# A change to a kernel

A Trainium2 kernel in Tile for eight cores. Each change is traced through the code before it is run; then its result is given, and at the end why.

## The inputs

From the reference program:

~~~python
kernel_name = 'mk_recurrent_d1_jaxref_r4_b42087'
~~~

The reference program's inputs, by name, type and shape, before any split over the cores:

~~~text
L0_attn_hidden_states: bfloat16 [4, 512, 1024]
L0_attn_Wq: bfloat16 [1024, 1024]
L0_attn_Wk: bfloat16 [1024, 1024]
L0_attn_Wv: bfloat16 [1024, 1024]
L0_attn_Wo: bfloat16 [1024, 1024]
L0_ffn_weight: bfloat16 [1024, 1024]
L0_ffn_bias: bfloat16 [1024]
L0_ffn_gate_w: bfloat16 [8, 1024]
L0_ffn_in_channel_scale: bfloat16 [8, 1024]
L0_ffn_out_channel_scale: bfloat16 [8, 1024]
~~~

## The kernel

This version passes the check below.

~~~python
from contextlib import ExitStack
import numpy as np
import ml_dtypes
import concourse.bass as bass
import concourse.tile as tile
from concourse import mybir
from concourse.libnrt import (
    PhysicalAddress,
    get_dma_mask_from_physical,
    logical_to_physical_core_id,
)
BF = mybir.dt.bfloat16
F32 = mybir.dt.float32
ACT = mybir.ActivationFunctionType
ALU = mybir.AluOpType
AX = mybir.AxisListType
POOL = mybir.EngineType.Pool
SP = mybir.EngineType.SP
def input_shard_spec():
    batch = ("core_a", "core_b")
    return {
        "L0_attn_hidden_states": (batch, None, None),
        "L0_attn_Wq": (None, "hbm"),
        "L0_attn_Wk": (None, "hbm"),
        "L0_attn_Wv": (None, "hbm"),
        "L0_attn_Wo": (None, "hbm"),
        "L0_ffn_weight": ("hbm", None),
        "L0_ffn_bias": ("hbm",),
        "L0_ffn_out_channel_scale": (None, "hbm"),
    }
def _tables():
    inv = 1.0 / 10000.0 ** (np.arange(0, 64, 2, dtype=np.float32) / 64)
    ang = np.arange(512, dtype=np.float32)[None, :] * inv[:, None].astype(np.float32)
    cs = np.stack([np.cos(ang), np.sin(ang)], axis=1)
    return np.tile(cs, (4, 1, 1)).astype(ml_dtypes.bfloat16)
def kernel(tc: tile.TileContext, ins: dict, outs: list) -> None:
    nc = tc.nc
    out = outs[0]
    x = ins["L0_attn_hidden_states"]
    cs_dram = nc.inline_tensor(_tables(), name="rot_tables")
    id_dram = nc.inline_tensor(np.eye(128, dtype=ml_dtypes.bfloat16), name="ident128")
    with ExitStack() as st:
        cst = st.enter_context(tc.sbuf_pool(name="cst", bufs=1))
        wk = st.enter_context(tc.sbuf_pool(name="wk", bufs=2))
        pmm = st.enter_context(tc.psum_pool(name="pmm", bufs=2))
        ps_ = st.enter_context(tc.psum_pool(name="ps", bufs=4))
        pt_ = st.enter_context(tc.psum_pool(name="pt", bufs=2))
        peerT = [cst.tile([128, 4, 128], BF, name=f"peerT{q}") for q in range(4)]
        pieces = [(0, 0, 512), (1, 0, 512), (2, 0, 512), (3, 0, 256), (3, 256, 256)]
        gath = [cst.tile([128, 8, n], BF, name=f"gath{i}") for i, (_, _, n) in enumerate(pieces)]
        x_sb = [cst.tile([128, 1024], BF, name=f"x{t}") for t in range(4)]
        Wv = cst.tile([128, 8, 512], BF, name="Wv")
        Wq = cst.tile([128, 8, 512], BF, name="Wq")
        Wk = cst.tile([128, 8, 512], BF, name="Wk")
        Wo_own = cst.tile([128, 4, 512], BF, name="Wo_own")
        Wo_peer = cst.tile([128, 4, 512], BF, name="Wo_peer")
        wt = cst.tile([128, 4, 1024], BF, name="wt")
        gate = cst.tile([8, 1024], BF, name="gate")
        ics4 = cst.tile([128, 1024], BF, name="ics4")
        ocs4 = cst.tile([128, 512], BF, name="ocs4")
        bias_b = cst.tile([128, 512], BF, name="bias_b")
        cs = cst.tile([128, 2, 512], BF, name="cs")
        ident = cst.tile([128, 128], BF, name="ident")
        warm = cst.tile([128, 1], F32, name="warm")
        nc.vector.memset(warm[:], 0.0)
        mhalf = cst.tile([128, 1], F32, name="mhalf")
        nc.vector.memset(mhalf[:], -0.5)
        nc.scalar.activation(warm[:], warm[:], ACT.Exp)
        wz = cst.tile([128, 512], BF, name="wz")
        nc.vector.memset(wz[:], 0.0)
        wps = pmm.tile([128, 512], F32, name="mm")
        for i in range(11):
            nc.tensor.matmul(wps[:], lhsT=wz[:, 0:128], rhs=wz[:], start=True, stop=True)
        def wview(w):
            return w[:, :].rearrange("(k p) c -> p k c", p=128)
        for t in range(4):
            nc.sync.dma_start(x_sb[t][:], x[0, t * 128:(t + 1) * 128, :])
        nc.scalar.dma_start(ident[:], id_dram[:, :])
        nc.scalar.dma_start(gate[:], ins["L0_ffn_gate_w"][:, :])
        for hh in range(2):
            nc.sync.dma_start(Wv[:, hh * 4:hh * 4 + 4, :], wview(ins["L0_attn_Wv"])[:, hh * 4:hh * 4 + 4, :])
        nc.sync.dma_start(Wk[:], wview(ins["L0_attn_Wk"]))
        nc.sync.dma_start(cs[:], cs_dram[:, :, :])
        nc.sync.dma_start(Wq[:], wview(ins["L0_attn_Wq"]))
        for r in range(4):
            nc.sync.dma_start(ics4[32 * r:32 * r + 8, :], ins["L0_ffn_in_channel_scale"][:, :])
            nc.sync.dma_start(ocs4[32 * r:32 * r + 8, :], ins["L0_ffn_out_channel_scale"][:, :])
        nc.sync.dma_start(wt[:], ins["L0_ffn_weight"][:, :].rearrange("(i p) k -> p i k", p=128))
        nc.sync.dma_start(bias_b[:], ins["L0_ffn_bias"][:].rearrange("(a c) -> a c", a=1).broadcast_to([128, 512]))
        pid = nc.sync.partition_id()
        half = nc.sync.snap(pid % 2)
        wo = ins["L0_attn_Wo"]
        nc.sync.dma_start(Wo_own[:], wo[bass.ds(half * 512, 512), :].rearrange("(k p) c -> p k c", p=128))
        nc.sync.dma_start(Wo_peer[:], wo[bass.ds(512 - half * 512, 512), :].rearrange("(k p) c -> p k c", p=128))
        flags = cst.tile([128, 8, 1], F32, name="flags")
        shared = [t[:] for t in peerT] + [t[:] for t in gath] + [flags[:]]
        scope = ExitStack()
        cc = scope.enter_context(tc.collective(replica_groups=[list(range(8))], shared_outs=shared, sems=10))
        vaug = [cst.tile([128, 8, 65], BF, name=f"vaug{t}") for t in range(4)]
        for t in range(4):
            nc.gpsimd.memset(vaug[t][:, :, 64:65], 1.0)
        rtp = cst.tile([128, 4, 4, 32], BF, name="rtp")
        nc.gpsimd.memset(rtp[:], 0.0)
        st.enter_context(tc.manual_schedule(engines={mybir.EngineType.PE}))
        xnT = cst.tile([128, 8, 512], BF, name="xnT")
        xns = {}
        mvs = {}
        def stats(t):
            rs = cst.tile([128, 1], F32, name=f"rs{t}")
            mv = cst.tile([128, 2], F32, name=f"mv{t}")
            if t == 1:
                junk = wk.tile([128, 1024], BF, name="t2")
                nm = cst.tile([128, 1], F32, name="nm")
                nc.scalar.activation(junk[:], x_sb[t][:], ACT.Copy, accum_out=mv[:, 0:1])
                nc.scalar.mul(nm[:], mv[:, 0:1], -1.0 / 1024)
                nc.scalar.activation(junk[:], x_sb[t][:], ACT.Square, bias=nm[:], accum_out=mv[:, 1:2])
                nc.gpsimd.tensor_scalar(rs[:], mv[:, 1:2], 1.0 / 1024, 1e-5, op0=ALU.mult, op1=ALU.add)
                mean = (nm[:], ALU.add)
            else:
                stt = cst.tile([128, 2, 6], F32, name=f"stt{t}")
                nc.vector.bn_stats(stt[:, 0, :], x_sb[t][:, 0:512])
                yield
                nc.vector.bn_stats(stt[:, 1, :], x_sb[t][:, 512:1024])
                nc.vector.bn_aggr(mv[:], stt[:])
                nc.gpsimd.tensor_scalar(rs[:], mv[:, 1:2], 1e-5, None, op0=ALU.add)
                mean = (mv[:, 0:1], ALU.subtract)
            nc.gpsimd.tensor_tensor(rs[:], rs[:], mhalf[:], op=ALU.pow)
            mvs[t] = (mean, rs)
            yield
        def norm(t):
            (mean, op), rs = mvs[t]
            xn = wk.tile([128, 1024], BF, name="raw" if t < 2 else "t1")
            nc.vector.tensor_scalar(xn[:], x_sb[t][:], mean, rs[:], op0=op, op1=ALU.mult)
            xns[t] = xn
        def trans(t):
            pst = ps_.tile([128, 8, 128], BF, name="s")
            for k in range(8):
                nc.tensor.transpose(pst[:, k, :], xns[t][:, k * 128:(k + 1) * 128], ident[:])
            if t < 2:
                nc.scalar.copy(xnT[:, :, t * 128:(t + 1) * 128], pst[:])
            elif t == 2:
                nc.vector.tensor_copy(xnT[:, :, t * 128:(t + 1) * 128], pst[:])
            else:
                nc.vector.tensor_copy(xnT[:, 0:4, t * 128:(t + 1) * 128], pst[:, 0:4, :])
                nc.scalar.copy(xnT[:, 4:8, t * 128:(t + 1) * 128], pst[:, 4:8, :])
        gT = cst.tile([128, 8, 8], BF, name="gT")
        def gate_trans():
            pst = pt_.tile([128, 8, 8], BF, name="t")
            for k in range(8):
                nc.tensor.transpose(pst[:, k, :], gate[:, k * 128:(k + 1) * 128], ident[0:8, 0:8])
            nc.scalar.copy(gT[:], pst[:])
        vmm = {}
        def vproj(t, eng, ks=range(8)):
            if t not in vmm:
                vmm[t] = pmm.tile([128, 512], F32, name="mm")
            mm = vmm[t]
            for k in ks:
                nc.tensor.matmul(mm[:], lhsT=xnT[:, k, t * 128:(t + 1) * 128], rhs=Wv[:, k, :], start=(k == 0), stop=(k == 7))
            if ks[-1] == 7:
                src = mm[:].rearrange("p (h d) -> p h d", d=64)
                if eng == "act":
                    nc.scalar.copy(vaug[t][:, :, 0:64], src)
                else:
                    nc.vector.tensor_copy(vaug[t][:, :, 0:64], src)
        rT4 = cst.tile([128, 512], BF, name="rT4")
        def router_logits():
            lg = pt_.tile([128, 4, 8], F32, name="t")
            for t in range(4):
                for k in range(8):
                    nc.tensor.matmul(lg[:, t, :], lhsT=xnT[:, k, t * 128:(t + 1) * 128], rhs=gT[:, k, :], start=(k == 0), stop=(k == 7))
            mx = cst.tile([128, 4], F32, name="mx")
            nc.vector.tensor_reduce(mx[:], lg[:], axis=AX.X, op=ALU.max)
            ex = cst.tile([128, 4, 8], F32, name="ex")
            nc.vector.tensor_tensor(ex[:], lg[:], mx[:].unsqueeze(2).broadcast_to([128, 4, 8]), op=ALU.subtract)
            nc.scalar.activation(ex[:], ex[:], ACT.Exp)
            sm = cst.tile([128, 4], F32, name="sm")
            nc.vector.tensor_reduce(sm[:], ex[:], axis=AX.X, op=ALU.add)
            nc.vector.reciprocal(sm[:], sm[:])
            nc.vector.tensor_tensor(ex[:], ex[:], sm[:].unsqueeze(2).broadcast_to([128, 4, 8]), op=ALU.mult)
            nc.gpsimd.tensor_copy(rtp[:, :, :, 0:8], ex[:].unsqueeze(2).broadcast_to([128, 4, 4, 8]))
        def router_trans():
            prt = pt_.tile([128, 512], BF, name="t")
            for t in range(4):
                nc.tensor.transpose(prt[:, t * 128:(t + 1) * 128], rtp[:, t, :, :].rearrange("p r e -> p (r e)"), ident[:])
            nc.vector.tensor_copy(rT4[:], prt[:])
        rot = {}
        PT = {}
        raws = {}
        def proj(nm, W, g, e):
            if e == 0:
                raws[nm, g] = wk.tile([128, 2, 512], BF, name="raw")
            raw = raws[nm, g]
            mm = pmm.tile([128, 512], F32, name="mm")
            for k in range(8):
                nc.tensor.matmul(mm[:], lhsT=W[:, k, g * 256 + e:(g + 1) * 256:2], rhs=xnT[:, k, :], start=(k == 0), stop=(k == 7))
            nc.scalar.copy(raw[:, e, :], mm[:])
            if e == 1:
                t1 = wk.tile([128, 2, 512], BF, name="t1")
                t2 = wk.tile([128, 2, 512], BF, name="t2")
                nc.vector.tensor_tensor(t1[:], raw[:], cs[:, 0:1, :].broadcast_to([128, 2, 512]), op=ALU.mult)
                nc.vector.tensor_tensor(t2[:], raw[:], cs[:, 1:2, :].broadcast_to([128, 2, 512]), op=ALU.mult)
                r = cst.tile([128, 2, 512], BF, name=f"rot_{nm}{g}")
                for e_ in range(2):
                    nc.vector.tensor_tensor(r[:, e_, :], t1[:, e_, :], t2[:, 1 - e_, :], op=ALU.add)
                rot[nm, g] = r
        def scores(g, kt):
            N = 512 - kt * 128
            P = cst.tile([128, 4, N], BF, name=f"P{g}{kt}")
            PT[g, kt] = P
            sp = [ps_.tile([128, 512], F32, name="s") for _ in range(4)]
            for e in range(2):
                for h in range(4):
                    rows = slice(32 * h, 32 * h + 32)
                    nc.tensor.matmul(
                        sp[h][:, 0:N],
                        lhsT=rot["k", g][rows, e, kt * 128:(kt + 1) * 128],
                        rhs=rot["q", g][rows, e, kt * 128:512],
                        start=(e == 0), stop=(e == 1), tile_position=(32 * h, 0),
                    )
            for h in range(4):
                nc.scalar.activation(P[:, h, :], sp[h][:, 0:N], ACT.Exp, scale=0.125)
            nc.gpsimd.affine_select(
                P[:, :, 0:128], P[:, :, 0:128], pattern=[[0, 4], [1, 128]],
                compare_op=ALU.is_ge, fill=0.0, base=0, channel_multiplier=-1,
            )
        wbT = cst.tile([128, 8, 512], BF, name="wbT")
        def wsign(i):
            nc.scalar.activation(wt[:, i, :], wt[:, i, :], ACT.Sign)
        def wtrans(i):
            pst = pt_.tile([128, 8, 128], BF, name="t")
            for k in range(8):
                nc.tensor.transpose(pst[:, k, :], wt[:, i, k * 128:(k + 1) * 128], ident[:])
            nc.vector.tensor_copy(wbT[:, :, i * 128:(i + 1) * 128], pst[:])
        xs = cst.tile([128, 8, 512], BF, name="xs")
        def in_scale(q):
            pi = [ps_.tile([128, 512], F32, name="s") for _ in range(4)]
            for r in range(4):
                k = q * 4 + r
                rows = slice(32 * r, 32 * r + 8)
                nc.tensor.matmul(pi[r][:], lhsT=ics4[rows, k * 128:(k + 1) * 128], rhs=rT4[rows, :], start=True, stop=True, tile_position=(32 * r, 0))
            for r in range(4):
                k = q * 4 + r
                if r % 2:
                    nc.scalar.copy(xs[:, k, :], pi[r][:])
                    nc.gpsimd.tensor_tensor(xs[:, k, :], xs[:, k, :], xnT[:, k, :], op=ALU.mult)
                else:
                    nc.vector.tensor_tensor(xs[:, k, :], pi[r][:], xnT[:, k, :], op=ALU.mult)
        osc = cst.tile([128, 4, 512], BF, name="osc")
        def out_scale():
            po = [ps_.tile([128, 512], F32, name="s") for _ in range(4)]
            for t in range(4):
                rows = slice(32 * t, 32 * t + 8)
                nc.tensor.matmul(po[t][:], lhsT=rT4[rows, t * 128:(t + 1) * 128], rhs=ocs4[rows, :], start=True, stop=True, tile_position=(32 * t, 0))
            for t in range(4):
                nc.scalar.copy(osc[:, t, :], po[t][:])
        zz = {}
        fmm = {}
        def ffn(t, c0=0, n=512, ks=range(8)):
            if t not in zz:
                zz[t] = cst.tile([128, 512], F32, name=f"z{t}")
            if (t, c0) not in fmm:
                fmm[t, c0] = pmm.tile([128, 512], F32, name="mm")
            mm = fmm[t, c0]
            for k in ks:
                nc.tensor.matmul(mm[:, 0:n], lhsT=xs[:, k, t * 128:(t + 1) * 128], rhs=wbT[:, k, c0:c0 + n], start=(k == 0), stop=(k == 7))
            if ks[-1] != 7:
                return
            u = wk.tile([128, 512], BF, name="u")
            nc.vector.tensor_tensor(u[:, 0:n], mm[:, 0:n], osc[:, t, c0:c0 + n], op=ALU.mult)
            nc.vector.tensor_tensor(u[:, 0:n], u[:, 0:n], bias_b[:, c0:c0 + n], op=ALU.add)
            th = wk.tile([128, 512], F32, name="th")
            nc.scalar.activation(th[:, 0:n], u[:, 0:n], ACT.Tanh, scale=0.5)
            nc.vector.scalar_tensor_tensor(zz[t][:, c0:c0 + n], th[:, 0:n], 1.0, u[:, 0:n], op0=ALU.add, op1=ALU.mult)
        ats = {}
        aT = [cst.tile([128, 4, 128], BF, name=f"aT{t}") for t in range(4)]
        rc = cst.tile([128, 4, 8, 1], F32, name="rc")
        def av(t, g):
            if t not in ats:
                ats[t] = cst.tile([128, 8, 64], BF, name=f"at{t}")
            at = ats[t]
            pa = pt_.tile([128, 4, 65], F32, name="t")
            for h in range(4):
                for kt in range(t + 1):
                    o = (t - kt) * 128
                    nc.tensor.matmul(pa[:, h, :], lhsT=PT[g, kt][:, h, o:o + 128], rhs=vaug[kt][:, g * 4 + h, :], start=(kt == 0), stop=(kt == t))
            r = rc[:, t, g * 4:g * 4 + 4, :]
            nc.vector.reciprocal(r, pa[:, :, 64:65])
            nc.vector.tensor_tensor(at[:, g * 4:(g + 1) * 4, :], pa[:, :, 0:64], r.broadcast_to([128, 4, 64]), op=ALU.mult)
        def at_trans(t):
            pst = pt_.tile([128, 4, 128], BF, name="t")
            flat = ats[t][:].rearrange("p h d -> p (h d)")
            for i in range(4):
                nc.tensor.transpose(pst[:, i, :], flat[:, i * 128:(i + 1) * 128], ident[:])
            nc.scalar.copy(aT[t][:], pst[:])
        def swap(cc, t):
            for arm in tc.SwitchCoreId([POOL], n=256):
                n4 = arm.node_id_4
                me = arm.pa.phys
                ph = logical_to_physical_core_id(arm.logical ^ 1, n4)
                tgt = PhysicalAddress.from_phys(ph, node_id=n4)
                mask = get_dma_mask_from_physical(me, ph)
                assert mask == 0xFFFF
                cc.remote_dma(
                    peerT[t][:], aT[t][:], remote_sem=cc.sems[t],
                    pid=tgt.pnc, routing_id=tgt.rid, dma_engine_mask=mask,
                )
            cc.wait_inc(cc.sems[t], 16, acquire=[peerT[t][:]])
        off = nc.vector.snap(nc.vector.partition_id() % 2 * 512)
        def oproj(i):
            t, c0, n = pieces[i]
            mm = pmm.tile([128, 512], F32, name="mm")
            for k in range(4):
                nc.tensor.matmul(mm[:, 0:n], lhsT=aT[t][:, k, :], rhs=Wo_own[:, k, c0:c0 + n], start=(k == 0), stop=False)
            for k in range(4):
                nc.tensor.matmul(mm[:, 0:n], lhsT=peerT[t][:, k, :], rhs=Wo_peer[:, k, c0:c0 + n], start=False, stop=(k == 3))
            y = wk.tile([128, 512], BF, name="y")
            nc.vector.scalar_tensor_tensor(y[:, 0:n], mm[:, 0:n], 0.5, zz[t][:, c0:c0 + n], op0=ALU.mult, op1=ALU.mult)
            nc.vector.tensor_tensor(gath[i][:, 0, :], y[:, 0:n], x_sb[t][:, bass.ds(off + c0, n)], op=ALU.add)
        def send(cc, i):
            t, c0, n = pieces[i]
            for arm in tc.SwitchCoreId([POOL, SP], n=256):
                lg_ = arm.logical
                rank = lg_ % 8
                n4 = arm.node_id_4
                base = lg_ - rank
                me = arm.pa.phys
                ph = logical_to_physical_core_id(base, n4)
                tgt = PhysicalAddress.from_phys(ph, node_id=n4)
                if rank:
                    cc.remote_dma(
                        gath[i][:, rank, :], gath[i][:, 0, :], remote_sem=cc.sems[4 + i],
                        pid=tgt.pnc, routing_id=tgt.rid,
                        dma_engine_mask=get_dma_mask_from_physical(me, ph),
                    )
                else:
                    total = sum(
                        bin(get_dma_mask_from_physical(logical_to_physical_core_id(base + r, n4), ph)).count("1")
                        for r in range(1, 8)
                    )
                    cc.wait_inc(cc.sems[4 + i], total, acquire=[gath[i][:, 1:8, :]])
                    if n == 512:
                        nc.sync.dma_start(
                            out[:, t * 128:(t + 1) * 128, :].rearrange("b p c -> p b c"),
                            gath[i][:].rearrange("p (b h) c -> p b (h c)", b=4),
                        )
                    else:
                        for h in range(2):
                            nc.sync.dma_start(
                                out[:, t * 128:(t + 1) * 128, h * 512 + c0:h * 512 + c0 + n].rearrange("b p c -> p b c"),
                                gath[i][:, h:8:2, :],
                            )
        def exact_attention(t):
            n = (t + 1) * 128
            at = ats[t]
            for g in range(2):
                for h in range(4):
                    rows = slice(32 * h, 32 * h + 32)
                    sp = ps_.tile([128, 512], F32, name="s")
                    for e in range(2):
                        nc.tensor.matmul(
                            sp[:, 0:n], lhsT=rot["q", g][rows, e, t * 128:n], rhs=rot["k", g][rows, e, 0:n],
                            start=(e == 0), stop=(e == 1), tile_position=(32 * h, 0),
                        )
                    sl = wk.tile([128, 512], F32, name="th")
                    nc.vector.tensor_copy(sl[:, 0:n], sp[:, 0:n])
                    nc.gpsimd.affine_select(
                        sl[:, t * 128:n], sl[:, t * 128:n], pattern=[[-1, 128]],
                        compare_op=ALU.is_ge, fill=-1e9, base=0, channel_multiplier=1,
                    )
                    m_ = wk.tile([128, 1], F32, name="m_")
                    nc.vector.tensor_reduce(m_[:], sl[:, 0:n], axis=AX.X, op=ALU.max)
                    nc.vector.tensor_scalar(m_[:], m_[:], -0.125, None, op0=ALU.mult)
                    p_ = wk.tile([128, 512], BF, name="p_")
                    nc.scalar.activation(p_[:, 0:n], sl[:, 0:n], ACT.Exp, scale=0.125, bias=m_[:])
                    pst = pt_.tile([128, 4, 128], BF, name="t")
                    for kt in range(t + 1):
                        nc.tensor.transpose(pst[:, kt, :], p_[:, kt * 128:(kt + 1) * 128], ident[:])
                    pT = wk.tile([128, 4, 128], BF, name="pT")
                    nc.vector.tensor_copy(pT[:, 0:t + 1, :], pst[:, 0:t + 1, :])
                    pa = pt_.tile([128, 65], F32, name="t")
                    for kt in range(t + 1):
                        nc.tensor.matmul(pa[:], lhsT=pT[:, kt, :], rhs=vaug[kt][:, g * 4 + h, :], start=(kt == 0), stop=(kt == t))
                    d_ = wk.tile([128, 1], F32, name="d_")
                    nc.vector.reciprocal(d_[:], pa[:, 64:65])
                    nc.vector.tensor_scalar(at[:, g * 4 + h, :], pa[:, 0:64], d_[:], None, op0=ALU.mult)
        ones = cst.tile([128, 1], F32, name="ones")
        nc.vector.memset(ones[:], 1.0)
        def check(cc):
            ok = cst.tile([128, 32], F32, name="ok")
            mine = cst.tile([128, 1], F32, name="mine")
            r = rc[:].rearrange("p t h o -> p (t h o)")
            nc.vector.tensor_scalar(ok[:], r, 1e-25, None, op0=ALU.is_ge)
            nc.vector.scalar_tensor_tensor(ok[:], r, 1e25, ok[:], op0=ALU.is_le, op1=ALU.mult)
            nc.vector.tensor_reduce(mine[:], ok[:], axis=AX.X, op=ALU.min)
            cc.remote_dma_broadcast_einops(flags[:], mine[:], remote_sem=cc.sems[9], repeat="R p f -> S p R f")
            cc.wait_inc(cc.sems[9], 16, acquire=[flags[:]])
        vi = cst.tile([1, 1], mybir.dt.int32, name="vi")
        def verdict():
            mn = cst.tile([128, 1], F32, name="mn")
            nc.vector.tensor_reduce(mn[:], flags[:].rearrange("p r o -> p (r o)"), axis=AX.X, op=ALU.min)
            ps = pt_.tile([1, 1], F32, name="t")
            nc.tensor.matmul(ps[:], lhsT=ones[:], rhs=mn[:], start=True, stop=True)
            nc.vector.tensor_copy(vi[:], ps[:])
        with tc.manual_schedule(engines={mybir.EngineType.DVE, POOL}):
            st_ = [stats(t) for t in range(4)]
            next(st_[0])
            next(st_[0])
            next(st_[2])
            norm(0)
            next(st_[1])
            next(st_[2])
            next(st_[3])
            norm(1)
            next(st_[3])
            norm(2)
            norm(3)
        trans(0)
        vproj(0, "act", range(4))
        trans(1)
        vproj(0, "act", range(4, 8))
        trans(2)
        trans(3)
        gate_trans()
        vproj(1, "act")
        router_logits()
        proj("k", Wk, 0, 0)
        proj("k", Wk, 0, 1)
        router_trans()
        proj("q", Wq, 0, 0)
        in_scale(0)
        wsign(0)
        proj("q", Wq, 0, 1)
        wsign(1)
        out_scale()
        proj("k", Wk, 1, 0)
        wtrans(0)
        in_scale(1)
        wsign(2)
        wtrans(1)
        proj("k", Wk, 1, 1)
        wsign(3)
        wtrans(2)
        scores(0, 0)
        proj("q", Wq, 1, 0)
        wtrans(3)
        scores(0, 1)
        proj("q", Wq, 1, 1)
        scores(0, 2)
        vproj(2, "dve")
        scores(0, 3)
        vproj(3, "dve")
        scores(1, 0)
        av(0, 0)
        av(1, 0)
        ffn(0)
        av(0, 1)
        scores(1, 1)
        at_trans(0)
        swap(cc, 0)
        av(2, 0)
        ffn(1)
        scores(1, 2)
        av(1, 1)
        oproj(0)
        send(cc, 0)
        at_trans(1)
        swap(cc, 1)
        scores(1, 3)
        av(2, 1)
        av(3, 0)
        ffn(2, ks=range(4))
        at_trans(2)
        swap(cc, 2)
        ffn(2, ks=range(4, 8))
        av(3, 1)
        oproj(1)
        send(cc, 1)
        at_trans(3)
        swap(cc, 3)
        check(cc)
        oproj(2)
        send(cc, 2)
        ffn(3, 0, 256)
        ffn(3, 256, 256)
        for i in range(3, 5):
            oproj(i)
            send(cc, i)
        verdict()
        scope.close()
        good = nc.values_load(vi[0:1, 0:1], min_val=0, max_val=128)
        with tc.If(good < 128):
            with tc.collective(replica_groups=[list(range(8))], shared_outs=shared, sems=9) as cc2:
                for t in range(4):
                    exact_attention(t)
                    at_trans(t)
                    swap(cc2, t)
                for i in range(5):
                    oproj(i)
                    send(cc2, i)
~~~

## The check

Each version is built for the chip and then run in the instruction-level simulator with its race detector on. The run must end, and the outputs must be finite and agree with the reference within bounds. A version can fail by a data race, a semaphore race, a deadlock, NaN or inf, wrong values, a read of memory that it has not written, or a refusal by the build. The simulator fills memory that was never written with NaN and refuses most reads of bytes that still belong to an earlier tile. Tile gives a tile its slot at its first write; tiles of one tag take their slots in the order in which the code first writes them, while other ready work may be reordered; a deadlock over slots is found when the kernel is built.

## Change 1, to the kernel above

~~~diff
--- before.py
+++ after.py
@@ -46,6 +46,7 @@
         ps_ = st.enter_context(tc.psum_pool(name="ps", bufs=4))
         pt_ = st.enter_context(tc.psum_pool(name="pt", bufs=2))
         peerT = [cst.tile([128, 4, 128], BF, name=f"peerT{q}") for q in range(4)]
+        LOCAL = 10
         pieces = [(0, 0, 512), (1, 0, 512), (2, 0, 512), (3, 0, 256), (3, 256, 256)]
         gath = [cst.tile([128, 8, n], BF, name=f"gath{i}") for i, (_, _, n) in enumerate(pieces)]
         x_sb = [cst.tile([128, 1024], BF, name=f"x{t}") for t in range(4)]
@@ -95,7 +96,7 @@
         flags = cst.tile([128, 8, 1], F32, name="flags")
         shared = [t[:] for t in peerT] + [t[:] for t in gath] + [flags[:]]
         scope = ExitStack()
-        cc = scope.enter_context(tc.collective(replica_groups=[list(range(8))], shared_outs=shared, sems=10))
+        cc = scope.enter_context(tc.collective(replica_groups=[list(range(8))], shared_outs=shared, sems=11))
         vaug = [cst.tile([128, 8, 65], BF, name=f"vaug{t}") for t in range(4)]
         for t in range(4):
             nc.gpsimd.memset(vaug[t][:, :, 64:65], 1.0)
@@ -301,9 +302,10 @@
                 mask = get_dma_mask_from_physical(me, ph)
                 assert mask == 0xFFFF
                 cc.remote_dma(
-                    peerT[t][:], aT[t][:], remote_sem=cc.sems[t],
+                    peerT[t][:], aT[t][:], remote_sem=cc.sems[t], local_sem=cc.sems[LOCAL],
                     pid=tgt.pnc, routing_id=tgt.rid, dma_engine_mask=mask,
                 )
+                cc.wait_inc(cc.sems[LOCAL], 16, acquire_for_writing=[aT[t][:]])
             cc.wait_inc(cc.sems[t], 16, acquire=[peerT[t][:]])
         off = nc.vector.snap(nc.vector.partition_id() % 2 * 512)
         def oproj(i):
@@ -327,11 +329,12 @@
                 ph = logical_to_physical_core_id(base, n4)
                 tgt = PhysicalAddress.from_phys(ph, node_id=n4)
                 if rank:
+                    mask = get_dma_mask_from_physical(me, ph)
                     cc.remote_dma(
-                        gath[i][:, rank, :], gath[i][:, 0, :], remote_sem=cc.sems[4 + i],
-                        pid=tgt.pnc, routing_id=tgt.rid,
-                        dma_engine_mask=get_dma_mask_from_physical(me, ph),
+                        gath[i][:, rank, :], gath[i][:, 0, :], remote_sem=cc.sems[4 + i], local_sem=cc.sems[LOCAL],
+                        pid=tgt.pnc, routing_id=tgt.rid, dma_engine_mask=mask,
                     )
+                    cc.wait_inc(cc.sems[LOCAL], bin(mask).count("1"), acquire_for_writing=[gath[i][:, 0, :]])
                 else:
                     total = sum(
                         bin(get_dma_mask_from_physical(logical_to_physical_core_id(base + r, n4), ph)).count("1")
@@ -385,16 +388,22 @@
                     nc.vector.tensor_scalar(at[:, g * 4 + h, :], pa[:, 0:64], d_[:], None, op0=ALU.mult)
         ones = cst.tile([128, 1], F32, name="ones")
         nc.vector.memset(ones[:], 1.0)
+        mine = cst.tile([128, 1], F32, name="mine")
         def check(cc):
             ok = cst.tile([128, 32], F32, name="ok")
-            mine = cst.tile([128, 1], F32, name="mine")
             r = rc[:].rearrange("p t h o -> p (t h o)")
             nc.vector.tensor_scalar(ok[:], r, 1e-25, None, op0=ALU.is_ge)
             nc.vector.scalar_tensor_tensor(ok[:], r, 1e25, ok[:], op0=ALU.is_le, op1=ALU.mult)
             nc.vector.tensor_reduce(mine[:], ok[:], axis=AX.X, op=ALU.min)
-            cc.remote_dma_broadcast_einops(flags[:], mine[:], remote_sem=cc.sems[9], repeat="R p f -> S p R f")
+            cc.remote_dma_broadcast_einops(
+                flags[:], mine[:], remote_sem=cc.sems[9], local_sem=cc.sems[LOCAL], repeat="R p f -> S p R f")
             cc.wait_inc(cc.sems[9], 16, acquire=[flags[:]])
         vi = cst.tile([1, 1], mybir.dt.int32, name="vi")
+        def sent(cc):
+            cc.wait_inc(
+                cc.sems[LOCAL], nc.gpsimd.remote_dma_broadcast_local_sem_inc,
+                acquire_for_writing=[mine[:]], block_collective=True,
+            )
         def verdict():
             mn = cst.tile([128, 1], F32, name="mn")
             nc.vector.tensor_reduce(mn[:], flags[:].rearrange("p r o -> p (r o)"), axis=AX.X, op=ALU.min)
@@ -486,10 +495,11 @@
             oproj(i)
             send(cc, i)
         verdict()
+        sent(cc)
         scope.close()
         good = nc.values_load(vi[0:1, 0:1], min_val=0, max_val=128)
         with tc.If(good < 128):
-            with tc.collective(replica_groups=[list(range(8))], shared_outs=shared, sems=9) as cc2:
+            with tc.collective(replica_groups=[list(range(8))], shared_outs=shared, sems=11) as cc2:
                 for t in range(4):
                     exact_attention(t)
                     at_trans(t)
@@ -497,3 +507,5 @@
                 for i in range(5):
                     oproj(i)
                     send(cc2, i)
+                check(cc2)
+                sent(cc2)
~~~

### Trace

1. The hunks, in order.
   - `LOCAL = 10` names a semaphore index.
   - The first collective goes from `sems=10` to `sems=11`.
   - `swap`: the remote DMA gains `local_sem=cc.sems[LOCAL]`, and the arm gains a wait of 16 that acquires `aT[t]` for writing.
   - `send`: the nonzero-rank arm gains the same `local_sem` and a wait for the mask's bit count that acquires `gath[i][:, 0, :]`.
   - `mine` moves out of `check`. The broadcast gains `local_sem=cc.sems[LOCAL]`, and no wait on it is added there.
   - New `sent`: a wait on `LOCAL` for `remote_dma_broadcast_local_sem_inc`, acquiring `mine`.
   - `sent(cc)` follows `verdict()`.
   - The fallback collective goes from `sems=9` to `sems=11` and gains `check(cc2)` and `sent(cc2)`.

2. Index range. `cc.sems` is indexed 0..3 by `swap`, 4..8 by `send` (`4 + i`, i up to 4), 9 by `check` and 10 by `LOCAL`. Eleven entries cover 0..10 in the first collective. The second also asks for eleven and uses 0..10. The old `sems=9` there covered 0..8, which was enough without `check`. No index is out of range.

3. Names and storage. `mine` is now a [128, 1] F32 tile of `cst`, four bytes per partition, as before. It is created once. `nc.vector.tensor_reduce(mine[:], ok[:], ...)` writes it before the broadcast reads it. In the fallback, `check(cc2)` writes the same tile again. Is the first broadcast's read finished by then? `sent(cc)` acquires `mine[:]` for writing before `scope.close()`, and the fallback comes after that, so this is intended to be closed by that wait. `ok` is made anew in `check(cc2)` under the same name. Its last reader in the first call is the `tensor_reduce` on the Vector engine, so the slot can be released. `rc` was fully written by the eight `av` calls: t = 0..3 with g = 0 and 1, which makes 32 values.

4. `swap`, first trip (t = 0). The DMA reads `aT[0]` and, with `assert mask == 0xFFFF`, raises `LOCAL` by 16. The wait directly after it asks for 16 on the same semaphore. Could another increment already be outstanding? `swap(cc, 0)` is the first user of `LOCAL`, so only its own increments can meet the wait. Could that wait hang both peers? It asks for completion of the core's own send. The wait for the peer's data, on `cc.sems[t]`, comes later in program order, and the send does not depend on it. No cycle appears in the printed lines.

5. The middle trips, in program order on the first collective: `swap 0`, `send 0`, `swap 1`, `swap 2`, `send 1`, `swap 3`. Each issues one DMA that raises `LOCAL` and waits for exactly that DMA's count before the next one. On rank 0, `send` issues no remote DMA and waits on `cc.sems[4 + i]` instead, so `LOCAL` has no send increments there and no send waits. Each nonzero rank adds popcount(mask) and waits for popcount(mask). Increments and waits balance in every arm. How `wait_inc` turns a count into a threshold when arms differ is not in the printed lines. At most one producer is in flight at each of these waits, so they are unambiguous.

6. `check(cc)` comes after `swap(cc, 3)`. Its broadcast has `local_sem=cc.sems[LOCAL]`. The only wait in `check` is `cc.wait_inc(cc.sems[9], 16, acquire=[flags[:]])`. Does that wait imply that the local increments have arrived? Semaphore 9 is raised on this core by data arriving in `flags`, while `LOCAL` is raised by this core's own sends finishing. Those sends go to all eight cores, and their completion is a separate event from arrivals here. The wait on 9 therefore does not order the broadcast's `LOCAL` increments. Call their number B, the constant that `sent` waits for.

7. Next in program order is `oproj(2)` and `send(cc, 2)`. Take rank 3. The new DMA reads `gath[2][:, 0, :]` and raises `LOCAL` by n = popcount(mask). Directly after it stands `cc.wait_inc(cc.sems[LOCAL], bin(mask).count("1"), acquire_for_writing=[gath[i][:, 0, :]])`. At this point two producers may be outstanding on `LOCAL`: B from the broadcast and n from this send. The wait asks for n more than what earlier waits consumed. Can the broadcast's B supply it? Nothing between `check` and this wait has waited for B, so yes. If all of B lands before the send does, the wait is met by B's increments while `gath[2][:, 0, :]` is still being read. If the send lands first, its own n meets it. A mixture is possible as well.

8. Does a queue order close this? The broadcast is issued before the send, but the Trainium skill's page on DMA says that completion is not FIFO per issuing engine, that each SDMA engine posts its own increment, and that two DMAs in flight sharing one semaphore let a later one fill an earlier one's count. It asks for one semaphore per in-flight slot. Issue order on the Pool queue therefore does not assign increments to waits. The suspicion of step 7 stays open.

9. The remaining sends. `send(cc, 3)` and `send(cc, 4)` repeat the pattern, each with B still unconsumed by its own wait. After `verdict()`, `sent(cc)` asks for B. In total, n2 + n3 + n4 + B increments meet n2 + n3 + n4 + B waits, so the last wait is reached only when everything has landed and no hang follows from the sum. The ambiguity lies at the intermediate waits. On rank 0 only `sent` follows the broadcast, so rank 0 is clean; the seven other ranks are exposed.

10. Does the early release damage data? `gath[2][:, 0, :]` is not written again until the fallback, after `sent(cc)` has seen the total. Values would probably survive. The wait itself is still one that different increments can meet, which is a fault for a race detector regardless of the numbers.

11. The fallback order is `send(cc2, 0..4)`, then `check(cc2)`, then `sent(cc2)`. There the broadcast is the only producer left when its wait runs, so the ambiguity of step 7 does not occur. The contrast comes from placement: in the first collective `check(cc)` stands ahead of three sends and `sent(cc)` behind them.

12. Weighing. Indices, storage, the `mine` lifetime and the balance of counts hold. Wrong values and a hang do not follow from the traced lines. What remains is `cc.sems[LOCAL]` with broadcast increments unwaited at the wait in `send(cc, 2)` on ranks 1..7, and it stands on every run of the first collective. The forecast is a semaphore race first met there. The main uncertainty is how strictly the wait's count is tied to its producer.

Verdict before the run: it fails with a semaphore race (chance of passing: 17 in 100).

### Result

The version failed with a semaphore race.

~~~text
concourse.bass_interp.WorkerRaceCondition: Worker process crashed during simulation: 1 (exit code 1), 5 (exit code 1), 6 (exit code 1), 8 (exit code 1)
Worker 1 raised bass_rust.SemaphoreRace: Pool (I-13756) waits for semaphore $111 collective_10_88 >= 96, which can be met by Pool (I-3516) (incremented it to 96) and also by Pool (I-4025) (incremented it to 112): on hardware the wait may pass after either.
(The other workers' errors are in this exception's `raised`, and on stderr.)
~~~

## Trying a fix

Pool I-13756 waits for slot 10 to reach 96, but I-3516's step to 96 and I-4025's step to 112 can both meet it. At 16 per send, or per padding by the join where rank 0 issues no send, `swap 0`, `send 0`, `swap 1`, `swap 2`, `send 1`, `swap 3` make 96; the seventh, likely the broadcast, makes 112. Steps 6 and 7 saw the shared slot, but step 5 took each `wait_inc` as executed. By default it only declares a count: the later send is ordered neither after that wait nor after the counted completions. The added `local_sem=cc.sems[LOCAL]` set this off everywhere. A repair can keep other sends out of each count. One slot per send does so for swaps, sends, broadcast and fallback; moving only `sent(cc)` would leave swaps and sends mixed.

~~~diff
--- before.py
+++ after.py
@@ -97,5 +97,5 @@
         shared = [t[:] for t in peerT] + [t[:] for t in gath] + [flags[:]]
         scope = ExitStack()
-        cc = scope.enter_context(tc.collective(replica_groups=[list(range(8))], shared_outs=shared, sems=11))
+        cc = scope.enter_context(tc.collective(replica_groups=[list(range(8))], shared_outs=shared, sems=20))
         vaug = [cst.tile([128, 8, 65], BF, name=f"vaug{t}") for t in range(4)]
         for t in range(4):
@@ -303,8 +303,8 @@
                 assert mask == 0xFFFF
                 cc.remote_dma(
-                    peerT[t][:], aT[t][:], remote_sem=cc.sems[t], local_sem=cc.sems[LOCAL],
+                    peerT[t][:], aT[t][:], remote_sem=cc.sems[t], local_sem=cc.sems[LOCAL + t],
                     pid=tgt.pnc, routing_id=tgt.rid, dma_engine_mask=mask,
                 )
-                cc.wait_inc(cc.sems[LOCAL], 16, acquire_for_writing=[aT[t][:]])
+                cc.wait_inc(cc.sems[LOCAL + t], 16, acquire_for_writing=[aT[t][:]])
             cc.wait_inc(cc.sems[t], 16, acquire=[peerT[t][:]])
         off = nc.vector.snap(nc.vector.partition_id() % 2 * 512)
@@ -332,8 +332,8 @@
                     mask = get_dma_mask_from_physical(me, ph)
                     cc.remote_dma(
-                        gath[i][:, rank, :], gath[i][:, 0, :], remote_sem=cc.sems[4 + i], local_sem=cc.sems[LOCAL],
+                        gath[i][:, rank, :], gath[i][:, 0, :], remote_sem=cc.sems[4 + i], local_sem=cc.sems[LOCAL + 4 + i],
                         pid=tgt.pnc, routing_id=tgt.rid, dma_engine_mask=mask,
                     )
-                    cc.wait_inc(cc.sems[LOCAL], bin(mask).count("1"), acquire_for_writing=[gath[i][:, 0, :]])
+                    cc.wait_inc(cc.sems[LOCAL + 4 + i], bin(mask).count("1"), acquire_for_writing=[gath[i][:, 0, :]])
                 else:
                     total = sum(
@@ -397,10 +397,10 @@
             nc.vector.tensor_reduce(mine[:], ok[:], axis=AX.X, op=ALU.min)
             cc.remote_dma_broadcast_einops(
-                flags[:], mine[:], remote_sem=cc.sems[9], local_sem=cc.sems[LOCAL], repeat="R p f -> S p R f")
+                flags[:], mine[:], remote_sem=cc.sems[9], local_sem=cc.sems[LOCAL + 9], repeat="R p f -> S p R f")
             cc.wait_inc(cc.sems[9], 16, acquire=[flags[:]])
         vi = cst.tile([1, 1], mybir.dt.int32, name="vi")
         def sent(cc):
             cc.wait_inc(
-                cc.sems[LOCAL], nc.gpsimd.remote_dma_broadcast_local_sem_inc,
+                cc.sems[LOCAL + 9], nc.gpsimd.remote_dma_broadcast_local_sem_inc,
                 acquire_for_writing=[mine[:]], block_collective=True,
             )
@@ -500,5 +500,5 @@
         good = nc.values_load(vi[0:1, 0:1], min_val=0, max_val=128)
         with tc.If(good < 128):
-            with tc.collective(replica_groups=[list(range(8))], shared_outs=shared, sems=11) as cc2:
+            with tc.collective(replica_groups=[list(range(8))], shared_outs=shared, sems=20) as cc2:
                 for t in range(4):
                     exact_attention(t)
~~~

Slots 10..13 serve the swaps, 14..18 the sends and 19 the broadcast, so 20 entries suffice in each collective. Every slot has one send per core, besides the join's padding, and its final count includes both; no other send can meet that wait. The new risk is the larger semaphore demand, 20 for each collective, or a count in the send arms that pads badly. The receive slots already use unequal arm totals, so a pass is likely. Chance of passing: 82 in 100.

The patched version passed the check.

The run confirms that one slot per send removes the reported race; it was not run on a chip. The patch cures the fault and adds no blocking wait. It gives up the single `LOCAL` slot: each collective asks for 20 entries instead of 11. "At 16 per send" is a guess from the step from 96 to 112; only the swaps' mask is asserted, and naming the broadcast as seventh is a guess too. "Every slot has one send per core" is false for rank 0: it issues no send on slots 14..18 and has only the join's padding there. The run tested no hunk alone.

## Why change 1 failed

By the tools' source, an increment that a wait did not count is safe when it is ordered after that wait, or after the increments that the wait counted. Nothing orders the later DMA's completion increment here, the one to 112, in either way: the waits between the two sends only declare. Before change 1 no remote DMA had a `local_sem`, so no `wait_inc` counted local completions.

On a chip only the checker objects, as far as the printed code shows: `aT`, `gath` and `mine` are rewritten only in the fallback, after the blocking `sent` (not run).

The trace in hindsight. The forecast was right; if a send adds 16, the wait is for the count announced by `swap` 3, before the broadcast and `send(cc, 2)`. Steps 6 to 8 reached the class: several producers on `LOCAL`, completion not FIFO.

Step 4, "so only its own increments can meet the wait", and step 5, "waits for exactly that DMA's count before the next one" and "At most one producer is in flight": false, the waits only declare. Step 7, "two producers may be outstanding": six earlier ones may be too. Step 9, "rank 0 is clean": false, four swaps and the broadcast share the slot there. Step 11, "the only producer left": false, same cause. Step 5 admitted an unprinted threshold rule. By the tools' source, the join after the arms pads each smaller total up to the largest, so step 5's "no send increments there" for rank 0 is false as well. The result settles the checker's strictness, left open in step 12. The patched version shows that the declared waits can stay where they are once each has its own slot.

To carry over. When local completion counts are added to several remote DMAs, check whether each wait executes or only declares, and whether a partial total on a shared semaphore can be met by different DMAs; a semaphore for each DMA removes the ambiguity. So does waiting only for the whole total, or ordering the later DMA after the wait or after the completions that it counts.
